# A change to a kernel

A Trainium2 kernel in raw Bass. Each change is traced through the code before it is run; then its result is given, and at the end why.

## The inputs

From the reference program:

~~~python
kernel_name = 'mk_cond_seq_d2_seqx_r4_d72e26'
~~~

The reference program's inputs, by name, type and shape:

~~~text
x: float32 [32, 256, 256]
cond_2048: float32 [32, 512]
mask_BxS_ff1: float32 [32, 256]
mask_BxS_ik0: int32 [32, 256]
L0_cond_norm_w: float32 [256]
L0_cond_norm_b: float32 [256]
L0_cond_q_w: float32 [256, 256]
L0_cond_q_b: float32 [256]
L0_cond_k_w: float32 [256, 256]
L0_cond_k_b: float32 [256]
L0_cond_v_w: float32 [256, 256]
L0_cond_v_b: float32 [256]
L0_cond_emb_w: float32 [512, 512]
L0_cond_emb_b: float32 [512]
L0_cond_sb_norm_w: float32 [256]
L0_cond_sb_norm_b: float32 [256]
L0_cond_out_w: float32 [256, 256]
L0_cond_out_b: float32 [256]
L1_cond_norm_scale: float32 [256]
L1_cond_norm_bias: float32 [256]
L1_cond_Wq: float32 [256, 256]
L1_cond_bq: float32 [256]
L1_cond_Wk: float32 [256, 256]
L1_cond_bk: float32 [256]
L1_cond_Wv: float32 [256, 256]
L1_cond_bv: float32 [256]
L1_cond_film_emb_W: float32 [512, 512]
L1_cond_film_emb_b: float32 [512]
L1_cond_film_norm_scale: float32 [256]
L1_cond_film_norm_bias: float32 [256]
L1_cond_film_out_W: float32 [256, 256]
L1_cond_film_out_b: float32 [256]
~~~

## The kernel

This version passes the check below. Parts that the changes do not touch are left out, as marked.

~~~python
from contextlib import ExitStack
import numpy as np
import concourse.bass as bass
from concourse import mybir
F32 = mybir.dt.float32
F32R = mybir.dt.float32r
I32 = mybir.dt.int32
ALU = mybir.AluOpType
ACT = mybir.ActivationFunctionType
AX = mybir.AxisListType
B = 32
T = 256
D = 256
# ... lines 14 to 24 left out
    "R1.6 S3.7 S2.0 S2.1 R1.7 S2.2 S2.3 S2.4 S2.5 S2.6 S2.7 S1.0 S1.1 S1.2 S1.3 S1.4 S1.5 S1.6 S1.7"
).split()
LOADS = (4, 2, 1, 5)
SHIFTS, MASKS = slice(3, 128, 32), slice(7, 128, 32)
TURNS = B + 5
# ... lines 30 to 35 stand in the diff
    return 16 * copies * (n // ring + 1)
def stage(t, i, lag):
    s = 8 * t + i - lag
    return s // 8, s % 8
def places():
    place, had, count, b = {}, {}, {"R": 0, "S": 0}, 0
    order = [(kind, *stage(t, int(i), LAG_M if kind == "R" else LAG_S)) for t in range(B) for kind, i in UNITS]
# ... lines 43 to 45 left out
    for kind, n, j in order:
        if not ok(n):
            continue
        count[kind] += 1
        if count["S"] == 0:
            b = 1 if count["R"] % 2 else 2
        elif kind == "S" and count["R"] == 8 * B:
            b = 0 if b == 1 else 1
        else:
            b = (b + 1) % 3
        place[kind, n, j] = b, had.get(b)
        had[b] = kind, n, j
    return place, had
# ... lines 59 to 64 stand in the diff
            return scope.enter_context(nc.sbuf_tensor("sb_" + name, shape, dt))
        def sem(name):
            return ctx.enter_context(nc.semaphore(name))
        psT = [ctx.enter_context(nc.psum_tensor(f"psT{i}", [128, 1024], F32)) for i in range(2)]
        psMM = ctx.enter_context(nc.psum_tensor("psM", [128, 1024], F32))
# ... lines 70 to 73 left out
        psX = ctx.enter_context(nc.psum_tensor("psX", [128, 512], F32))
        Woh = [sb(f"Woh{l}", [128, 2, D]) for l in range(2)]
        Wol = [sb(f"Wol{l}", [128, 2, D]) for l in range(2)]
        W0h, W0l = sb("W0h", [128, 3, 2, D]), sb("W0l", [128, 3, 2, D])
        W1h, W1l = sb("W1h", [128, 3, 2, D]), sb("W1l", [128, 3, 2, D])
        with ExitStack() as first:
            heads_of = [[sb(f"{c}s{i}", [128, 8, T], scope=first) for c in "QK"] for i in range(RING)]
            Qs, Ks = ([pair[w] for pair in heads_of] for w in range(2))
        later = [sb(f"v{i}", [128, 2, T]) for i in range(8 * RING)]
        Vp = [sb(f"Vp{i}", [128, 2, H, 17]) for i in range(RING)]
        ident = sb("ident", [128, 128])
        xt = [sb(f"xt{i}", [128, 2, D]) for i in range(2)]
        xn = sb("xn", [128, 2, D])
        xT = sb("xT", [128, 2, T])
        xT2 = sb("xT2", [128, 2, T])
        qp = [sb(f"qp{i}", [128, 2, 2, T]) for i in range(2)]
        yT = [sb(f"yT{i}", [128, 4, T]) for i in range(2)]
        yr = sb("yr", [128, 2, D])
        Yn = [sb(f"Yn{i}", [128, 4, 2, 2, 32]) for i in range(2)]
        rb = sb("rb", [128, 5, D])
        ob0, qb1, vb1, ob1 = (rb[:, r:r + 1, :].to_broadcast([128, 2, D]) for r in range(1, 5))
        vb = sb("vb", [128, 2, D])
# ... lines 96 to 102 left out
        rs = sb("rs", [128, 4])
        nm = sb("nm", [128, 4])
        rd = sb("rd", [128, H])
        rd2 = sb("rd2", [128, 4, 8])
        xT1 = [xT[:, :, :], xT2[:, :, :]]
# ... lines 108 to 122 left out
        xTl = [sb(f"xTl{i}", [128, 2, T]) for i in range(2)]
        with ExitStack() as first:
            EW = sb("EW", [128, 2, 4, 2 * D], scope=first)
        with ExitStack() as first:
            P = [sb(f"P{i}", [128, 1024], scope=first) for i in range(4)]
        last = [sb(f"w{i}", [128, 2, T]) for i in range(8)]
        with ExitStack() as first:
            W0 = sb("W0", [128, 3, 2, D], scope=first)
            W1 = sb("W1", [128, 3, 2, D], scope=first)
            Wo = [sb(f"Wo{l}", [128, 2, D], scope=first) for l in range(2)]
            cond_sb = sb("cond", [B, 2 * D], scope=first)
            tc = sb("tc", [128, 4, B], scope=first)
            fr, ones = (sb(n, [32, 2, T], scope=first) for n in ("fr", "ones"))
            sc = sb("sc", [128, 2, 2, B], scope=first)
            ev = sb("ev", [128, 2, 4, B], scope=first)
            es = sb("es", [128, 2, 2 * D], scope=first)
            sum4 = sb("sum4", [128, B], scope=first)
            mrow, mr2, mr3, keep = (sb(f"m{i}", [B, T], scope=first) for i in range(4))
            irow = sb("irow", [B, T], I32, scope=first)
# ... lines 142 to 147 stand in the diff
            return units.pop(0)
        y0 = [unit() for _ in range(3)]
        xr = [unit() for _ in range(3)]
        xb = [unit() for _ in range(2)]
        ub, th = ([[unit() for _ in range(2)], None] for _ in range(2))
# ... lines 153 to 161 left out
        R = [psT[0][:, 0:512], psT[0][:, 512:1024], psT[1][:, 0:512], psT[1][:, 512:1024],
             psM[0][:, :], psM[1][:, :], psY[:, :], psX[:, :]]
        r_qt, r_kt, r_o1, r_f1, r_k, r_tr = (R[b].rearrange("p (k t) -> p k t", k=2) for b in (2, 3, 4, 5, 6, 7))
        r_o0, r_kv = r_f1, r_k
        r_last = (R[7][:, 0:D], R[3][:, 0:D])
        r_qv = psT[0][:, :].rearrange("p (i w t) -> p i w t", i=2, w=2)
        Wqvh, Wqvl = (w[:, 0:3:2, :, :].rearrange("p w k n -> p k w n") for w in (W1h, W1l))
        apart = {("q", 0): R[0], ("k", 0): R[1], ("v", 0): R[2], ("q", 1): R[0], ("v", 1): R[1]}
        def home(what, n):
            return apart.get((what, n), psX[:, :])
        s_ld = [sem(f"s_ld{i}") for i in range(4)]
# ... lines 173 to 178 stand in the diff
        s_vm, s_vb, s_v = sem("s_vm"), sem("s_vb"), sem("s_v")
        s_sm, s_mx, s_cx, s_ct, s_cs = (sem(f"s_{n}") for n in ("sm", "mx", "cx", "ct", "cs"))
        s_cin = [sem(f"s_cin{i}") for i in range(2)]
        s_sT, s_ex, s_pv, s_ye, s_yt, s_yd, s_yr, s_y = (
            sem(f"s_{n}") for n in ("sT", "ex", "pv", "ye", "yt", "yd", "yr", "y"))
        s_yo = [sem(f"s_yo{i}") for i in range(2)]
        p_ve, p_pe, p_act, p_pool, p_mneg, p_film = (
            sem(f"p_{n}") for n in ("ve", "pe", "act", "pool", "mneg", "film"))
        p_fill, p_vb, s_cond = sem("p_fill"), sem("p_vb"), sem("s_cond")
        p_sum, p_zero = sem("p_sum"), sem("p_zero")
        s_md = sem("s_md")
        e_y0 = [sem(f"e_y0{i}") for i in range(3)]
        e_xr = [sem(f"e_xr{i}") for i in range(3)]
        e_kr = [sem(f"e_kr{i}") for i in range(2)]
        e_out = [sem(f"e_out{i}") for i in range(7)]
        (e_f0, e_f1, e_o0, e_o1, e_tr, e_k, e_qv, e_kt, e_qt, e_kv, e_y) = (
            sem(f"e_{n}") for n in ("f0", "f1", "o0", "o1", "tr", "k", "qv", "kt", "qt", "kv", "y"))
        (e_u0, e_u1, e_t0, e_t1, e_xn, e_xT, e_ke, e_kn, e_vk, e_qe, e_yn) = (
            sem(f"e_{n}") for n in ("u0", "u1", "t0", "t1", "xn", "xT", "ke", "kn", "vk", "qe", "yn"))
        (e_h0, e_h1, e_x1, e_st0, e_st1, e_xl, e_dq, e_mk, e_mq, e_bd, e_ken, e_yd, e_ob) = (
            sem(f"e_{n}") for n in ("h0", "h1", "x1", "st0", "st1", "xl", "dq", "mk", "mq", "bd", "ken", "yd",
                                    "ob"))
        e_hlast = sem("e_hlast")
        e_xb, e_xo, e_rs0, e_rs1, e_qs = (sem(f"e_{n}") for n in ("xb", "xo", "rs0", "rs1", "qs"))
        e_hh0, e_hh1, e_hl0, e_hl1, e_kd, e_kb, s_wo = (
            sem(n) for n in ("e_hh0", "e_hh1", "e_hl0", "e_hl1", "e_kd", "e_kb", "s_wo"))
# ... lines 205 to 212 left out
        def _(sp):
            def xload(n):
                sp.dma_start(xt[n % 2][:, :, :], x[n].rearrange("(k p) d -> p k d", p=128)).then_inc(s_x[n % 2], 16)
            def filled(i):
                for w, tile in enumerate((Qs[i], Ks[i])):
                    sp.dma_start(tile[3:128:4, :, :], ones[:, w:w + 1, :].to_broadcast([32, 8, T])).then_inc(p_fill, 16)
            xload(0)
# ... lines 220 to 226 left out
            xload(1)
            sp.dma_start(W0[:, 2, :, :], weights[:, 0, 2]).then_inc(s_lw[2], 16)
            sp.dma_start(rb[:, 0, :], rows[0:1, :].to_broadcast([128, D])).then_inc(s_ld[1], 16)
# ... lines 230 to 238 left out
            def others():
                sp.dma_start(W1[:, :, :, :], weights[:, 1, 0:3]).then_inc(s_ld[3], 16)
                sp.dma_start(diag[:, :], diag_d).then_inc(s_ld[3], 16)
                sp.dma_start(rb[:, 1:5, :], rows[1:5].rearrange("(a r) n -> a r n", a=1).to_broadcast([128, 4, D]))\
# ... lines 243 to 247 left out
            def parts(n, w):
# ... lines 249 to 251 left out
                if w:
                    for o in range(2):
                        sp.dma_start(dst[64 * o + 7:64 * o + 64:32, :, :],
                                     md[n].rearrange("c (a t) -> c a t", a=1).to_broadcast([2, 8, T])).then_inc(b, 16)
                else:
                    sp.dma_start(dst[SHIFTS, :, :], zero[:, :]).then_inc(b, 16)
                sp.wait_ge(s_hi, 2 * n + w + 1)
                for r in ((0, 2), (0, 1))[w]:
# ... lines 260 to 265 stand in the diff
            def ystore(n):
                sp.wait_ge(s_y, n + 1)
                sp.dma_start(yd[n], Yn[n % 2][:, :, :, :, :].rearrange("p a i k c -> p (a i k c)")).then_inc(s_yo[n % 2], 16)
            def load(n):
                if n >= 3:
                    sp.wait_ge(e_xb, n - 2)
                sp.dma_start(xr[n % 3], x[n].rearrange("(k p) d -> p k d", p=128)).then_inc(e_xr[n % 3], 16)
            def yload(n):
# ... lines 274 to 276 left out
                by_block = yd[n].rearrange("(b s) (a e) -> a s b e", s=32, a=4)
                tile = y0[n % 3].rearrange("p k t -> p (k t)").rearrange("p (b e) -> p b e", b=4)
                for q in range(4):
                    sp.dma_start(tile[32 * q:32 * q + 32, :, :], by_block[q]).then_inc(e_y0[n % 3], 16)
            def key_mask(n):
                if n >= 2:
                    sp.wait_ge(e_mk, n - 1)
                sp.dma_start(kr[n % 2][:, 0, :], nd[n:n + 1, :].to_broadcast([128, T])).then_inc(e_kr[n % 2], 16)
            def second(t):
# ... lines 286 to 292 left out
                        sp.wait_ge(e_ob, B + i)
                        sp.dma_start(out[B - 1, 128 * i:128 * i + 128, :], x1[(B - 1) % 7][:, i, :])\
                            .then_inc(e_out[(B - 1) % 7], 16)
                elif ok(t - 6):
                    n = t - 6
# ... lines 298 to 308 stand in the diff
                    parts(t, 0)
                if ok(t - 2):
# ... lines 311 to 316 stand in the diff
                    others()
                if t == 2:
                    sp.wait_ge(s_md, 32)
                if t == B:
                    for n in range(3):
# ... lines 322 to 335 left out
        def _(g):
# ... lines 337 to 339 left out
            def xnorm(n):
                g.wait_ge(s_st, 4 * n + 4)
                if n >= 1:
                    g.wait_ge(s_xn, n)
                k = slice(0, 2)
                g.tensor_scalar(ve[:, k], mv[:, k, 1], EPS, None, ALU.add).then_inc(s_rs, 1)
                g.wait_ge(s_rs, 3 * n + 1)
                g.tensor_tensor(rs[:, k], ve[:, k], ph[:, :], ALU.pow).then_inc(s_rs, 1)
                g.tensor_scalar(nm[:, k], mv[:, k, 0], -1.0, 0.0, ALU.mult, ALU.add).then_inc(s_rs, 1)
# ... lines 349 to 360 stand in the diff
                    g.wait_ge(s_y, n)
                k = slice(2, 4)
                g.tensor_scalar(ve[:, k], mv[:, k, 1], EPS, None, ALU.add).then_inc(s_yr, 1)
                g.wait_ge(s_yr, 3 * n + 1)
                g.tensor_tensor(rs[:, k], ve[:, k], ph[:, :], ALU.pow).then_inc(s_yr, 1)
                g.tensor_scalar(nm[:, k], mv[:, k, 0], -1.0, 0.0, ALU.mult, ALU.add).then_inc(s_yr, 1)
# ... lines 367 to 369 left out
                for k in range(2):
                    ins = g.tensor_scalar(Yn[n % 2][:, :, :, k, :].rearrange("p a i c -> p i a c"),
                                          yr[:, k, :].rearrange("p (i a c) -> p i a c", i=2, a=4),
                                          nm[:, 2 + k:3 + k], rs[:, 2 + k:3 + k], ALU.add, ALU.mult)
                ins.then_inc(s_y, 1)
            def split(n, w):
                g.wait_ge(s_qf, 2 * n + w + 1)
                g.tensor_scalar(qp[w][:, 0, :, :].bitcast(F32R), qp[w][:, 1, :, :], 1.0, 0.0, ALU.mult, ALU.add)\
                    .then_inc(s_hi, 1)
                g.wait_ge(s_hi, 2 * n + w + 1)
                g.tensor_tensor(qp[w][:, 1, :, :].bitcast(F32R), qp[w][:, 1, :, :], qp[w][:, 0, :, :], ALU.subtract)\
                    .then_inc(s_lo, 1)
            def csplit(n):
# ... lines 383 to 387 left out
                g.tensor_scalar(hi.bitcast(F32R), c, 1.0, 0.0, ALU.mult, ALU.add).then_inc(s_cx, 1)
                g.wait_ge(s_cx, 2 * n + 1)
                g.tensor_tensor(lo.bitcast(F32R), c, hi, ALU.subtract).then_inc(s_cx, 1)
            def vmask(n):
                if n == 0:
                    g.wait_ge(p_act, 1)
                g.wait_ge(s_vb, n + 1)
                if n >= RING:
                    g.wait_ge(s_pv, 4 * (n - RING) + 4)
                for k in range(2):
                    ins = g.tensor_scalar(Vp[n % RING][:, k, :, 0:16], vb[:, k, :].rearrange("p (h d) -> p h d", d=DH),
                                          mT[:, k, n:n + 1], 1.0, ALU.mult, ALU.mult)
                ins.then_inc(s_v, 1)
            g.wait_ge(p_pool, 2)
            xnorm(0)
# ... lines 403 to 406 left out
            def xb_(n):
# ... lines 408 to 412 left out
                g.tensor_tensor(xb[n % 2], xr[n % 3], ob0, ALU.add).then_inc(e_xb, 1)
            def rs_(n, l, used):
# ... lines 415 to 418 left out
                g.tensor_scalar(ve[:, k], mv[:, k, 1], EPS, None, ALU.add).then_inc(e_rs[l], 1)
                g.wait_ge(e_rs[l], 4 * n + 1)
                g.tensor_tensor(rs[:, k], ve[:, k], ph[:, :], ALU.pow).then_inc(e_rs[l], 1)
                g.wait_ge(e_rs[l], 4 * n + 2)
                g.tensor_tensor(ve[:, k], mv[:, k, 0], rs[:, k], ALU.mult).then_inc(e_rs[l], 1)
                g.wait_ge(e_rs[l], 4 * n + 3)
                g.tensor_scalar(nm[:, k], ve[:, k], -1.0, None, ALU.mult).then_inc(e_rs[l], 1)
            def last_rs(i):
# ... lines 427 to 429 left out
                g.tensor_scalar(ve[:, k], mv[:, k, 1], EPS, None, ALU.add).then_inc(e_rs1, 1)
                g.wait_ge(e_rs1, 4 * n + 2 * i + 1)
                g.tensor_tensor(rs[:, k], ve[:, k], ph[:, i:i + 1], ALU.pow).then_inc(e_rs1, 1)
            def xo_(n):
                g.wait_ge(e_xn, n + 1)
                g.tensor_tensor(x1[n % 7], x1[n % 7], ob1, ALU.add).then_inc(e_xo, 1)
            def kb_(n):
# ... lines 437 to 439 left out
                g.tensor_tensor(kb[:, 0, :], kx[:, :], bq[:, 4:6], ALU.add).then_inc(e_kb, 1)
                g.wait_ge(e_kb, 2 * n + 1)
                g.tensor_tensor(kb[:, 1, :], bq[:, 4:6], kb[:, 0, :], ALU.subtract).then_inc(e_kb, 1)
            def ken_(n):
# ... lines 444 to 446 left out
                for i in range(2):
                    ins = g.tensor_scalar(ken[:, i, :], ke[:, i, :], kd2[:, i:i + 1], 1.0, ALU.mult, ALU.mult)
                ins.then_inc(e_ken, 1)
            def hl_(n):
# ... lines 451 to 453 left out
                g.tensor_tensor(hl[1][n % 2].bitcast(F32R), hb[1][n % 2], hh[1][n % 2], ALU.subtract).then_inc(e_hl1, 1)
            def qs_(n):
                g.wait_ge(e_mq, n + 1)
                q4 = tq[n % 2].rearrange("p k (h d) -> p (k h) d", d=DH)
                g.tensor_tensor(q4, q4, qm[:, :].rearrange("p (h a) -> p h a", a=1).to_broadcast([128, 2 * H, DH]),
                                ALU.add).then_inc(e_qs, 1)
            def second(t):
# ... lines 461 to 468 left out
                    xo_(t - 1)
                if ok(t - 2):
                    ken_(t - 2)
                if ok(t - 5):
                    hl_(t - 5)
# ... lines 474 to 490 stand in the diff
            csplit(B - 1)
            g.wait_ge(s_sT, 8 * (B - 3))
            xb_(0)
            ynorm(B - 4)
            rs_(0, 0, e_xn)
# ... lines 496 to 533 left out
        def _(a):
            a.wait_ge(s_ld[0], 16 * LOADS[0])
            a.activation(ones[:, :, :].bitcast(F32R), fr[:, :, :], ACT.Identity)
            a.wait_ge(p_pe, 1)
            for k, dst in enumerate((mT, kT)):
                ins = a.activation(dst[:, :, :], psX[:, 2 * B * k:2 * B * k + 2 * B].rearrange("p (k b) -> p k b", k=2),
                                   ACT.Identity)
# ... lines 541 to 545 left out
                if G >= 4:
                    a.wait_ge(s_pv, (G - 4) // 2 + 1)
                a.activation(P[G % 4][:, :], pairs[place["S", n, g][0]][:, :], ACT.Exp).then_inc(s_ex, 1)
            def exps(t, i):
                n, g = stage(t, i, LAG_S)
# ... lines 551 to 561 stand in the diff
                    a.wait_ge(s_in[w][(n - 1) % RING], landed(n - 1, RING, (4, 5)[w]))
                for o in range(2):
                    ins = a.activation(qp[w][:, 1, o, :], home("qk"[w], n)[:, T * o:T * o + T], ACT.Identity,
                                       bias=bq[:, 2 * w + o:2 * w + o + 1])
                ins.then_inc(s_qf, 1)
            def cturned(n):
# ... lines 568 to 570 left out
                a.activation(ct[:, :].bitcast(F32R), psY[0:64, 0:128], ACT.Identity).then_inc(s_cs, 1)
            def yturn(n, half):
                a.wait_ge(s_pv, 4 * n + 2 * half + 2)
                if n >= 2:
                    a.wait_ge(s_yt, 2 * n - 2)
                a.activation(yT[n % 2][:, 2 * half:2 * half + 2, :], psY[:, :].rearrange("p (g t) -> p g t", g=2),
                             ACT.Identity).then_inc(s_ye, 1)
            def u_(n, l, src):
# ... lines 579 to 583 left out
                for d in range(2):
                    ins = a.activation(ub[l][n % 2][:, d, :], src[:, d, :], ACT.Identity,
# ... lines 586 to 589 left out
                if n >= 2:
                    a.wait_ge(e_h[l], n - 1)
                a.activation(th[l][n % 2], ub[l][n % 2], ACT.Tanh).then_inc(e_t[l], 1)
            def xn_(n):
                a.wait_ge(e_rs0, 4 * n + 4)
# ... lines 595 to 601 stand in the diff
                ins.then_inc(e_xn, 1)
            def yn_(n):
                a.wait_ge(e_rs1, 4 * n + 4)
                if n >= 2:
                    a.wait_ge(e_f1, n - 1)
                for i in range(2):
                    ins = a.activation(yn[n % 2][:, i, :], yr[:, i, :], ACT.Identity, bias=nm[:, 2 + i:3 + i],
                                       scale=rs[:, 2 + i:3 + i])
                ins.then_inc(e_yn, 1)
            def xT_(n):
# ... lines 612 to 615 left out
                a.activation(xT1[n % 2].bitcast(F32R), r_tr, ACT.Identity).then_inc(e_xT, 1)
# ... lines 617 to 624 left out
            def vk_(n):
# ... lines 626 to 628 left out
                for i in range(2):
                    ins = a.activation(vk[n % 2][:, i, :], r_qv[:, i, 1, :], ACT.Identity, scale=kT[:, i, n:n + 1])
                ins.then_inc(e_vk, 1)
            def hh_(n, l):
# ... lines 633 to 635 left out
                a.activation(hh[l][n % 2].bitcast(F32R), hb[l][n % 2], ACT.Identity).then_inc(e_hh[l], 1)
# ... lines 637 to 641 left out
            def kn_(n):
# ... lines 643 to 645 left out
                a.activation(kn[n % 2], r_kt, ACT.Identity).then_inc(e_kn, 1)
# ... lines 647 to 672 left out
            def last_u(d):
                a.wait_ge(e_f1, B)
                a.wait_ge(e_h1, B - 2)
                a.activation(ub[1][last][:, d, :], r_f1[:, d, :], ACT.Identity, bias=FB[:, 1, d, B - 1:B],
# ... lines 677 to 681 left out
            def last_hh(d):
                a.wait_ge(e_h1, B + d)
                a.wait_ge(e_o1, B - 2)
                a.activation(hh[1][last][:, d, :].bitcast(F32R), hb[1][last][:, d, :], ACT.Identity)\
                    .then_inc(e_hh1, 1)
            def biases(w):
                a.wait_ge(p_pe, 2 + w)
                a.wait_ge(s_ld[1], 16 * LOADS[1])
                for c in range(2 * w, 2 * w + 2):
                    ins = a.activation(bq[:, c:c + 1], psM[w][:, c % 2:c % 2 + 1], ACT.Identity, bias=col[:, 0, 4 + c:5 + c])
                ins.then_inc(p_act, 1)
                a.wait_ge(p_act, 2 + w)
            def embedded(l):
                a.wait_ge(p_pe, 6 + l)
                a.activation(es[:, l, :], psT[0][:, 512 * l:512 * l + 512], ACT.Identity).then_inc(p_act, 1)
            def gathered():
                a.wait_ge(p_pe, 9)
                a.activation(ev[:, :, :, :], psT[0][:, 0:8 * B].rearrange("p (l o b) -> p l o b", l=2, o=4), ACT.Identity)
                for o in range(2):
                    a.activation(bq[:, 4 + o:5 + o], psT[0][:, 256 + o:257 + o], ACT.Identity,
                                 bias=col[:, 1, 6 + o:7 + o])
                    ins = a.activation(bq[:, 6 + o:7 + o], psT[0][:, 258 + o:259 + o], ACT.Identity,
                                       bias=col[:, 1, 16 + o:17 + o])
                ins.then_inc(p_act, 1)
            for t in range(B):
# ... lines 707 to 715 left out
                if ok(t - 4):
                    yturn(t - 4, 0)
# ... lines 718 to 727 left out
                if ok(t - 4):
                    yturn(t - 4, 1)
# ... lines 730 to 743 left out
            yturn(B - 4, 0)
            exponents(B - 4, 7)
            exponents(B - 3, 0)
            yturn(B - 4, 1)
# ... lines 748 to 752 left out
            yturn(B - 3, 0)
# ... lines 754 to 758 left out
            yturn(B - 3, 1)
# ... lines 760 to 765 left out
            yturn(B - 2, 0)
# ... lines 767 to 776 left out
            yturn(B - 2, 1)
# ... lines 778 to 782 left out
            yturn(B - 1, 0)
# ... lines 784 to 789 left out
            yturn(B - 1, 1)
# ... lines 791 to 840 left out
        def _(v):
            def stats(n, k):
                if k == 0:
                    v.wait_ge(s_x[n % 2], landed(n, 2))
                    if n >= 1:
                        v.wait_ge(s_xn, n)
                v.bn_stats(st[:, k, :], xt[n % 2][:, k, :]).then_inc(s_st, 1)
                v.wait_ge(s_st, 4 * n + 2 * k + 1)
                v.bn_aggr(mv[:, k, :], st[:, k, :]).then_inc(s_st, 1)
            v.memset(psY[:, T:2 * T], 0.0).then_inc(p_zero, 1)
            stats(0, 0)
            stats(0, 1)
# ... lines 853 to 855 left out
            v.tensor_scalar(keep[:, :], mr3[:, :], -1.0, 1.0, ALU.mult, ALU.add).then_inc(p_mneg, 1)
            v.wait_ge(p_mneg, 2)
            v.tensor_scalar(mr3[:, :], mr3[:, :], NEG, None, ALU.mult).then_inc(p_mneg, 1)
            v.tensor_scalar(mr2[:, :], mrow[:, :], -1.0, 1.0, ALU.mult, ALU.add).then_inc(p_ve, 1)
            v.wait_ge(p_ve, 1)
            v.tensor_scalar(mr2[:, :], mr2[:, :], -1000000.0, None, ALU.mult).then_inc(p_ve, 1)
# ... lines 862 to 864 left out
            v.tensor_tensor(mp[:, 1, :].bitcast(F32R), mr2[:, :], mp[:, 0, :], ALU.subtract).then_inc(p_ve, 1)
            def first_weight(n):
                v.wait_ge(s_lw[n], 16)
                for k in range(2):
                    ins = v.tensor_scalar(W0h[:, n, k, :].bitcast(F32R), W[0][n][:, k, :], col[:, 0, k:k + 1], None,
                                          ALU.mult)
                ins.then_inc(s_w0, 1)
                v.wait_ge(s_w0, 2 * n + 1)
                for k in range(2):
                    ins = v.scalar_tensor_tensor(W0l[:, n, k, :].bitcast(F32R), W[0][n][:, k, :], col[:, 0, k:k + 1],
                                                 W0h[:, n, k, :], ALU.mult, ALU.subtract)
# ... lines 876 to 878 left out
            def film(m):
                if m < 2:
                    v.wait_ge(p_act, 7)
                    for d in range(2):
                        v.tensor_scalar(sc[:, m, d, :], ev[:, m, d, :], col[:, m, 8 + d:9 + d], 1.0, ALU.add, ALU.add)\
                            .then_inc(p_film, 1)
                elif m < 6:
                    l, d = divmod(m - 2, 2)
                    v.wait_ge(p_film, 6)
                    v.tensor_scalar(FA[:, l, d, :], sc[:, l, d, :], col[:, l, 12 + d:13 + d], 0.5, ALU.mult, ALU.mult)\
                        .then_inc(p_film, 1)
                    v.scalar_tensor_tensor(FB[:, l, d, :], sc[:, l, d, :], col[:, l, 14 + d:15 + d], ev[:, l, 2 + d, :],
                                           ALU.mult, ALU.add).then_inc(p_film, 1)
                elif m < 8:
                    v.wait_ge(p_film, 14)
                    for d in range(2):
                        v.tensor_scalar(FB[:, m - 6, d, :], FB[:, m - 6, d, :], col[:, m - 6, 10 + d:11 + d], 0.5, ALU.add,
                                        ALU.mult).then_inc(p_film, 1)
# ... lines 897 to 901 left out
            def second_weight(n, part, k):
                if part == 0:
                    v.tensor_scalar(W1h[:, n, k, :].bitcast(F32R), W[1][n][:, k, :], col[:, 1, k:k + 1], None, ALU.mult)\
                        .then_inc(s_w1, 1)
                else:
                    v.wait_ge(s_w1, 4 * n + 2)
                    v.scalar_tensor_tensor(W1l[:, n, k, :].bitcast(F32R), W[1][n][:, k, :], col[:, 1, k:k + 1],
                                           W1h[:, n, k, :], ALU.mult, ALU.subtract).then_inc(s_w1, 1)
            def out_weight(l, m):
                if m == 0:
                    v.tensor_copy(Woh[l][:, :, :].bitcast(F32R), Wo[l][:, :, :]).then_inc(s_wo, 1)
                else:
                    v.wait_ge(s_wo, 3 * l + 1)
                    v.tensor_tensor(Wol[l][:, m - 1, :].bitcast(F32R), Wo[l][:, m - 1, :], Woh[l][:, m - 1, :],
                                    ALU.subtract).then_inc(s_wo, 1)
            def for_later(m):
                if m < 10:
                    film(m)
                elif m < 22:
                    second_weight((m - 10) // 4, (m - 10) // 2 % 2, m % 2)
                elif m < 28:
# ... lines 923 to 927 left out
                scores = pairs[place["R", n, j][0]][:, :].rearrange("p (k t) -> p k t", k=4)
                v.tensor_reduce(cm[n % 2][:, 4 * j:4 * j + 4], scores, AX.X, ALU.max, negate=True).then_inc(s_mx, 1)
            def xlow(n):
                v.wait_ge(s_xT, n + 1)
                if n >= 1:
# ... lines 933 to 938 stand in the diff
                    v.wait_ge(p_vb, 1)
                else:
                    v.wait_ge(s_v, n)
                v.tensor_tensor(vb[:, :, :], home("v", n).rearrange("p (k d) -> p k d", k=2),
                                rb[:, 0:1, :].to_broadcast([128, 2, D]), ALU.add).then_inc(s_vb, 1)
            def divide(n, k):
                v.wait_ge(s_yt, 2 * n + k + 1)
                if n >= 1:
                    v.wait_ge(s_y, n)
                ps = psY[:, :].rearrange("p (h d) -> p h d", d=32)
                v.reciprocal(rd[:, :], ps[:, :, 16]).then_inc(s_yd, 1)
                v.wait_ge(s_yd, 8 * n + 4 * k + 1)
                v.tensor_tensor(yr[:, k, :].rearrange("p (h d) -> p h d", d=DH), ps[:, :, 0:16],
                                rd[:, :].rearrange("p (h a) -> p h a", a=1).to_broadcast([128, H, DH]),
                                ALU.mult).then_inc(s_yd, 1)
# ... lines 954 to 965 left out
            def h_(n, l):
# ... lines 967 to 969 left out
                v.scalar_tensor_tensor(hb[l][n % 2], th[l][n % 2], 1.0, ub[l][n % 2], ALU.add, ALU.mult)\
                    .then_inc(e_h[l], 1)
            def x1_(n):
# ... lines 973 to 976 left out
                v.tensor_tensor(x1[n % 7], r_o0, xb[n % 2], ALU.add).then_inc(e_x1, 1)
# ... lines 978 to 995 left out
            def xl_(n):
# ... lines 997 to 1000 left out
                v.tensor_tensor(xTl[n % 2][:, :, :].bitcast(F32R), r_tr, xT1[n % 2], ALU.subtract).then_inc(e_xl, 1)
            def dk_(n):
# ... lines 1003 to 1006 left out
                for i in range(2):
                    ins = v.tensor_tensor_reduce(km[:, i, :], r_k[:, i, :], kr[n % 2][:, 0, :], 1.0, 2.0 * NEG, ALU.add,
# ... lines 1009 to 1015 left out
            def bd_(n):
# ... lines 1017 to 1019 left out
                for f in range(2):
                    ins = v.scalar_tensor_tensor(BD[:, 2 * (n % 2) + f, 0:128], r_kv[:, f, 0:128], bq[:, 6 + f:7 + f],
                                                 diag[:, :], ALU.add, ALU.mult)
                ins.then_inc(e_bd, 1)
            def yd_(n):
# ... lines 1025 to 1032 left out
                v.tensor_tensor(yr[:, :, :].rearrange("p i (f h e) -> p (i f) h e", f=2, e=DH),
                                ps[:, :, 0:128].rearrange("p c (h e) -> p c h e", e=DH),
                                rd2[:, :, :].rearrange("p c (h a) -> p c h a", a=1).to_broadcast([128, 4, 8, DH]),
                                ALU.mult).then_inc(e_yd, 1)
            def hl_(n):
# ... lines 1038 to 1040 left out
                v.tensor_tensor(hl[0][n % 2].bitcast(F32R), hb[0][n % 2], hh[0][n % 2], ALU.subtract).then_inc(e_hl0, 1)
            def ob_(n):
                v.wait_ge(e_o1, n + 1)
                v.wait_ge(e_xo, n + 1)
                v.tensor_tensor(x1[n % 7], r_o1, x1[n % 7], ALU.add).then_inc(e_ob, 1)
            last = (B - 1) % 2
            def last_yd(i):
# ... lines 1048 to 1053 left out
                v.tensor_tensor(yr[:, i, :].rearrange("p (f h e) -> p f h e", f=2, e=DH),
                                ps[:, c, 0:128].rearrange("p c (h e) -> p c h e", e=DH),
                                rd2[:, c, :].rearrange("p c (h a) -> p c h a", a=1).to_broadcast([128, 2, 8, DH]),
                                ALU.mult).then_inc(e_yd, 1)
# ... lines 1058 to 1064 left out
            def last_yn():
# ... lines 1066 to 1068 left out
                for i in range(2):
                    ins = v.tensor_scalar(yn[n % 2][:, i, :], yr[:, i, :], mv[:, 2 + i, 0:1], rs[:, 2 + i:3 + i],
                                          ALU.subtract, ALU.mult)
                ins.then_inc(e_yn, 1)
            def last_h(d):
                v.wait_ge(e_t1, B + d)
                v.wait_ge(e_o1, B - 2)
                v.scalar_tensor_tensor(hb[1][last][:, d, :], th[1][last][:, d, :], 1.0, ub[1][last][:, d, :], ALU.add,
                                       ALU.mult).then_inc(e_h1, 1)
            def last_hl(d):
                v.wait_ge(e_hh1, B + d)
                v.wait_ge(e_o1, B - 2)
                v.scalar_tensor_tensor(hl[1][last][:, d, :].bitcast(F32R), hb[1][last][:, d, :], 1.0,
                                       hh[1][last][:, d, :], ALU.mult, ALU.subtract).then_inc(e_hlast, 1)
            def last_ob(i):
# ... lines 1084 to 1086 left out
                v.tensor_tensor(x1[n % 7][:, i, :], r_last[i], x1[n % 7][:, i, :], ALU.add).then_inc(e_ob, 1)
            def dq_(n):
# ... lines 1089 to 1091 left out
                v.tensor_tensor(tq[n % 2], r_qv[:, :, 0, :], qb1, ALU.add).then_inc(e_dq, 1)
# ... lines 1093 to 1132 left out
            def first_turn():
                first_weight(1)
                stats(1, 0)
                stats(1, 1)
                v.wait_ge(s_rs, 6)
                v.wait_ge(s_xtr, 1)
                for k in range(2):
                    ins = v.tensor_scalar(xn[:, k, :], xt[1][:, k, :], mv[:, k, 0:1], rs[:, k:k + 1],
                                          ALU.subtract, ALU.mult)
                ins.then_inc(s_xn, 1)
                first_weight(2)
                v.wait_ge(p_pe, 4)
                v.tensor_tensor(rb[:, 0, :], rb[:, 0, :], psY[:, 0:256], ALU.add).then_inc(p_vb, 1)
            def swish():
                v.tensor_reduce(sum4[:, :], ident[:, :].rearrange("p (j b) -> p b j", j=4), AX.X, ALU.add)\
                    .then_inc(p_sum, 1)
                v.wait_ge(p_act, 4)
                v.scalar_tensor_tensor(cT[:, :, :], tc[:, :, :], 1.0, psY[:, 0:4 * B].rearrange("p (k b) -> p k b", k=4),
                                       ALU.add, ALU.mult).then_inc(p_film, 1)
                v.wait_ge(p_film, 1)
                v.tensor_scalar(cT[:, :, :], cT[:, :, :], 0.5, None, ALU.mult).then_inc(p_film, 1)
            for t in range(B):
                if t == 3:
                    v.wait_ge(p_pe, 8)
                    v.tensor_tensor(rb[:, 2, :], rb[:, 2, :], psT[0][:, 512:768], ALU.add).then_inc(p_ve, 1)
                maxima(t, 0)
# ... lines 1159 to 1171 stand in the diff
                    swish()
                maxima(t, 3)
# ... lines 1174 to 1192 stand in the diff
            ystats(B - 5, 1)
            reduce(B - 2, 6)
            reduce(B - 2, 7)
            reduce(B - 1, 0)
            reduce(B - 1, 1)
            divide(B - 4, 0)
# ... lines 1199 to 1203 left out
            divide(B - 4, 1)
# ... lines 1205 to 1209 left out
            divide(B - 3, 0)
# ... lines 1211 to 1220 left out
            divide(B - 3, 1)
# ... lines 1222 to 1225 left out
            divide(B - 2, 0)
            ystats(B - 2, 0)
            divide(B - 2, 1)
# ... lines 1229 to 1231 left out
            divide(B - 1, 0)
            ystats(B - 1, 0)
            divide(B - 1, 1)
# ... lines 1235 to 1295 left out
        def _(pe):
# ... lines 1297 to 1307 left out
            def turned(dst, src):
                for a in range(2):
                    for b in range(2):
                        ins = pe.transpose(dst[:, a, 128 * b:128 * b + 128], src[b][:, 128 * a:128 * a + 128],
# ... lines 1312 to 1337 left out
            for n, src in enumerate((mrow, keep)):
                for k in range(2):
                    c = 2 * B * n + B * k
                    ins = pe.transpose(psX[:, c:c + B], src[:, 128 * k:128 * k + 128], ident[0:B, 0:B])
            ins.then_inc(p_pe, 1)
            pe.wait_ge(p_act, 1)
            def freed_pair(kind, n, j):
                b, before = place[kind, n, j]
# ... lines 1346 to 1372 left out
            def for_maxima(n, j):
# ... lines 1374 to 1376 left out
                if 8 * n + j == 0:
                    pe.wait_ge(s_vb, 1)
# ... lines 1379 to 1385 left out
            def values(n, gr, free=False):
# ... lines 1387 to 1391 left out
                elif gr == 0 and n >= 1:
                    pe.wait_ge(s_yd, 8 * n - 2)
                elif gr == 0:
                    pe.wait_ge(s_cs, 2)
                elif gr == 2:
                    pe.wait_ge(s_ye, 2 * n + 1)
                for m in range(2):
                    for j in range(4):
                        Pj = P[(8 * n + 2 * gr + j // 2) % 4]
                        c0, y0 = 512 * (j % 2) + 256 * m, T * (gr % 2)
                        ins = pe.matmul(psY[32 * j:32 * j + 17, y0:y0 + T], Vp[n % RING][:, m, 4 * gr + j, :],
                                        Pj[:, c0:c0 + 256], start=(m == 0), stop=(m == 1))
                ins.then_inc(s_pv, 1)
            def cturn(n, free=False):
# ... lines 1406 to 1408 left out
                elif n >= 2:
                    pe.wait_ge(s_ye, 2 * n - 2)
                elif n >= 1:
# ... lines 1412 to 1414 left out
            def yturn(n, k, free=False):
                if free or not ok(n + 2):
                    pe.wait_ge(s_ye, 2 * n + 2)
                if free:
                    pass
                elif k == 1:
                    pe.wait_ge(s_yd, 8 * n + 2)
                elif ok(n + 2):
                    pe.wait_ge(s_cs, n + 3)
                for q in range(4):
                    ins = pe.transpose(psY[:, 128 * q:128 * q + 128], yT[n % 2][:, q, 128 * k:128 * k + 128],
                                       ident[:, :])
                ins.then_inc(s_yt, 1)
            def xturn(n):
                pe.wait_ge(s_xn, n + 1)
                if n == 2:
                    pe.wait_ge(s_qf, 4)
                elif n >= 3:
                    pe.wait_ge(s_vb, n)
                for d in range(2):
                    for k in range(2):
                        ins = pe.transpose(psX[:, 256 * d + 128 * k:256 * d + 128 * k + 128],
                                           xn[:, k, 128 * d:128 * d + 128], ident[:, :])
                ins.then_inc(s_xtr, 1)
# ... lines 1439 to 1444 stand in the diff
                    pe.wait_ge(s_w0, 2 * w + 2)
                for o in range(2):
                    ins = product(home("qk"[w], n)[:, 256 * o:256 * o + 256], (W0h[:, w, :, :], W0l[:, w, :, :]), (xT, xT2), o=o)
                ins.then_inc(s_qm, 1)
            def vals(n):
                if n >= 1:
                    pe.wait_ge(s_qf, 2 * n + 2)
                else:
                    pe.wait_ge(s_w0, 6)
                for k in range(2):
                    dst = home("v", n)[:, 256 * k:256 * k + 256]
                    ins = product(dst, (xT, xT2), (W0h[:, 2, :, :], W0l[:, 2, :, :]), o=k)
                ins.then_inc(s_vm, 1)
            def o0_(n):
                if n == 0:
                    kind, m, i = at_last[2]
                    pe.wait_ge(s_mx if kind == "R" else s_ex, 8 * m + i + 1)
# ... lines 1462 to 1465 left out
                elif n >= 1:
                    pe.wait_ge(e_x1, n)
                natural(r_o0, 0, n).then_inc(e_o0, 1)
            def k_(n):
# ... lines 1470 to 1475 left out
                elif n >= 1:
# ... lines 1477 to 1480 left out
            def qv_(n):
# ... lines 1482 to 1484 left out
                elif n >= 1:
# ... lines 1486 to 1547 left out
            def tr_(n):
                if n == 0:
                    pe.wait_ge(s_vb, B)
# ... lines 1551 to 1553 left out
                turned(r_tr, [xn[:, i, :] for i in range(2)]).then_inc(e_tr, 1)
# ... lines 1555 to 1601 left out
            def embeddings(step):
# ... lines 1603 to 1608 left out
                elif step == 1:
                    pe.wait_ge(s_vb, 2)
                    embed(1).then_inc(p_pe, 1)
                elif step == 2:
# ... lines 1613 to 1617 left out
                elif step == 3:
                    pe.wait_ge(p_act, 6)
                    gather(1)
                    column(psT[0][:, 258:260], 1, 2).then_inc(p_pe, 1)
                else:
                    pe.wait_ge(p_act, 6)
                    row(psT[0][:, 512:768], 1, 0).then_inc(p_pe, 1)
            for t in range(B):
# ... lines 1626 to 1632 stand in the diff
                if t == 3:
                    embeddings(3)
                if ok(t - 4):
                    values(t - 4, 0)
                    values(t - 4, 1)
# ... lines 1638 to 1656 left out
                if t in RAMP:
# ... lines 1658 to 1663 left out
                if ok(t) and t not in RAMP:
                    qk(t, 1)
                if t == 0:
                    second_column()
                if ok(t - 4):
                    yturn(t - 4, 0)
# ... lines 1670 to 1678 stand in the diff
                if t == 2:
                    embeddings(4)
            for_maxima(B - 2, 3)
            scored(B - 4, 4)
            for_maxima(B - 2, 4)
# ... lines 1684 to 1703 left out
            yturn(B - 4, 0, True)
# ... lines 1705 to 1716 left out
            yturn(B - 4, 1, True)
# ... lines 1718 to 1737 left out
            yturn(B - 3, 0, True)
# ... lines 1739 to 1748 left out
            yturn(B - 3, 1, True)
# ... lines 1750 to 1756 left out
            yturn(B - 2, 0, True)
# ... lines 1758 to 1760 left out
            yturn(B - 2, 1, True)
# ... lines 1762 to 1767 left out
            yturn(B - 1, 0, True)
            pe.wait_ge(s_yd, 8 * (B - 1) + 2)
            yturn(B - 1, 1, True)
# ... lines 1771 to 1816 left out
def packed(inputs):
    w = [by_d(layer(inputs, 0, "q_w k_w")) + layer(inputs, 0, "v_w out_w"), layer(inputs, 1, "Wq Wk Wv film_out_W")]
    w = np.stack([np.stack([np.asarray(a).reshape(2, 128, D) for a in ws]) for ws in w])
# ... lines 1820 to 1824 left out
    fill = np.zeros((2, 16, 2, T), np.float32)
    fill[:, 1::8, 0] = fill[:, 0::8, 1] = 1.0
    r = np.stack([np.asarray(a) for a in layer(inputs, 0, "v_b out_b") + layer(inputs, 1, "bq bv film_out_b")])
    return {
        "weights": np.ascontiguousarray(w.transpose(3, 0, 1, 2, 4)),
        "emb": np.ascontiguousarray(e.reshape(2, 4, 128, 2 * D).transpose(2, 0, 1, 3)),
# ... lines 1831 to 1834 left out
        "fill": fill.reshape(32, 2, T),
    }
def kernel(**inputs):
# ... lines 1838 to 1845 left out
    for name, a in (given | packed(inputs)).items():
        a = np.ascontiguousarray(a)
        arrays[f"in_{name}"] = a
        args.append(nc.dram_tensor(f"in_{name}", a.shape, mybir.dt.from_np(a.dtype), kind="ExternalInput").ap())
    args.append(nc.dram_tensor("out_0", (B, T, D), F32, kind="ExternalOutput").ap())
# ... lines 1851 to 1853 left out
~~~

## The check

Each version is built for the chip and then run in the instruction-level simulator with its race detector on. The run must end, and the outputs must be finite and agree with the reference within bounds. A version can fail by a data race, a semaphore race, a deadlock, NaN or inf, wrong values, a read of memory that it has not written, or a refusal by the build. The simulator fills memory that was never written with NaN and refuses most reads of bytes that still belong to an earlier tile.

## Change 1, to the kernel above

~~~diff
--- before.py
+++ after.py
@@ -30,6 +30,7 @@
 ROUNDS = B + 6
 EARLY = 2
 RAMP = (2, 3)
+BY_BLOCK = 6
 def ok(n):
     return 0 <= n < B
 def landed(n, ring, copies=1):
@@ -59,6 +60,7 @@
 def kernel_body(nc, x, cond, mask_f, mask_i, weights, emb, cols, rows, ident_d, diag_d, fill, out):
     md = nc.dram_tensor("mask_parts", (B, 2, T), F32, kind="Internal").ap()
     nd = nc.dram_tensor("key_mask", (B, T), F32, kind="Internal").ap()
+    xnd = nc.dram_tensor("x_normed", (B, 128, 2 * D), F32, kind="Internal").ap()
     yd = nc.dram_tensor("y_normed", (B, 128, 2 * D), F32, kind="Internal").ap()
     with ExitStack() as ctx:
         def sb(name, shape, dt=F32, scope=ctx):
@@ -142,6 +144,8 @@
             mp = sb("mp", [B, 2, T], scope=first)
         own = [sb(f"u{i}", [128, 2, T]) for i in range(13)]
         yF = [sb(f"yF{i}", [128, 2, T]) for i in range(2)]
+        xs = sb("xs", [128, 4, 2, 2, 32])
+        xB, xF = (sb(n, [128, 2, T]) for n in ("xB", "xF"))
         W = [[w[:, n, :, :] for n in range(3)] + [Wo[l][:, :, :]] for l, w in enumerate((W0, W1))]
         units = [u[:, :, :] for u in own + later + last]
         def unit():
@@ -173,6 +177,7 @@
         s_x = [sem(f"s_x{i}") for i in range(2)]
         s_st, s_rs, s_xn, s_xtr, s_xT, s_xl = (sem(f"s_{n}") for n in ("st", "rs", "xn", "xtr", "xT", "xl"))
         s_w0, s_w1 = sem("s_w0"), sem("s_w1")
+        s_nd, s_nb, s_xf = sem("s_nd"), sem("s_nb"), sem("s_xf")
         s_lw = [sem(f"s_lw{i}") for i in range(3)]
         s_qm, s_qf, s_hi, s_lo = (sem(f"s_{n}") for n in ("qm", "qf", "hi", "lo"))
         s_in = [[sem(f"s_{c}in{i}") for i in range(RING)] for c in "qk"]
@@ -260,6 +265,17 @@
                     sp.dma_start(dst[r:128:4, :, :], qp[w][:, 0, :, :]).then_inc(b, 16)
                 sp.wait_ge(s_lo, 2 * n + w + 1)
                 sp.dma_start(dst[1 + w:128:4, :, :], qp[w][:, 1, :, :]).then_inc(b, 16)
+            def nstore(n):
+                sp.wait_ge(s_xn, n + 1)
+                sp.dma_start(xnd[n], xs[:, :, :, :, :].rearrange("p a i k c -> p (a i k c)")).then_inc(s_nd, 16)
+            def nblocks(n):
+                sp.wait_ge(s_nd, 16 * (n - BY_BLOCK + 1))
+                if n > BY_BLOCK:
+                    sp.wait_ge(s_xf, n - BY_BLOCK)
+                by_block = xnd[n].rearrange("(b s) (a e) -> a s b e", s=32, a=4)
+                tile = xB[:, :, :].rearrange("p k t -> p (k t)").rearrange("p (b e) -> p b e", b=4)
+                for q in range(4):
+                    sp.dma_start(tile[32 * q:32 * q + 32, :, :], by_block[q]).then_inc(s_nb, 16)
             def c_in(n):
                 sp.wait_ge(s_cs, n + 1)
                 sp.dma_start(Qs[n % RING][SHIFTS, :, :], ct[:, :]).then_inc(s_cin[n % 2], 16)
@@ -298,11 +314,16 @@
                     sp.wait_ge(e_ob, n + 1)
                     sp.dma_start(out[n].rearrange("(k p) d -> p k d", p=128), x1[n % 7]).then_inc(e_out[n % 7], 16)
             for t in range(TURNS):
-                if ok(t + 2):
+                if ok(t + 2) and t < BY_BLOCK - 1:
                     sp.wait_ge(s_xn, t + 1)
                     xload(t + 2)
+                if ok(t + 3) and t >= BY_BLOCK - 1:
+                    sp.wait_ge(s_xn, t + 2)
+                    xload(t + 3)
                 if ok(t - 5):
                     ystore(t - 5)
+                if ok(t + 2) and t + 2 > BY_BLOCK:
+                    nstore(t + 2)
                 if t < RING:
                     sp.wait_ge(p_fill, 32 * t + 32)
                 if ok(t):
@@ -311,6 +332,12 @@
                     c_in(t - 2)
                 if ok(t):
                     parts(t, 1)
+                if t + 2 == BY_BLOCK:
+                    sp.wait_ge(s_xn, t + 2)
+                    xload(t + 3)
+                    nstore(t + 2)
+                if ok(t + 2) and t + 2 >= BY_BLOCK:
+                    nblocks(t + 2)
                 if t + 1 < RING:
                     filled(t + 1)
                 if t == 0:
@@ -349,12 +376,23 @@
                 if n == 1:
                     return
                 g.wait_ge(s_rs, 3 * n + 3)
-                if n >= 1:
+                if n > BY_BLOCK:
+                    g.wait_ge(s_nd, 16 * (n - BY_BLOCK))
+                elif 1 <= n < BY_BLOCK:
                     g.wait_ge(s_xtr, n)
                 for k in range(2):
-                    ins = g.tensor_scalar(xn[:, k, :], xt[n % 2][:, k, :], nm[:, k:k + 1], rs[:, k:k + 1],
-                                          ALU.add, ALU.mult)
+                    if n < BY_BLOCK:
+                        ins = g.tensor_scalar(xn[:, k, :], xt[n % 2][:, k, :], nm[:, k:k + 1], rs[:, k:k + 1],
+                                              ALU.add, ALU.mult)
+                    else:
+                        ins = g.tensor_scalar(xs[:, :, :, k, :].rearrange("p a i c -> p i a c"),
+                                              xt[n % 2][:, k, :].rearrange("p (i a c) -> p i a c", i=2, a=4),
+                                              nm[:, k:k + 1], rs[:, k:k + 1], ALU.add, ALU.mult)
                 ins.then_inc(s_xn, 1)
+            def xlow(n):
+                g.wait_ge(s_xT, n + 1)
+                g.wait_ge(s_vm, n)
+                g.tensor_tensor(xT2[:, :, :].bitcast(F32R), xF[:, :, :], xT[:, :, :], ALU.subtract).then_inc(s_xl, 1)
             def ynorm(n):
                 g.wait_ge(s_yd, 8 * n + 8)
                 if n >= 1:
@@ -474,17 +512,23 @@
                 if ok(t - 3):
                     rs_(t - 3, 1, e_yn)
             for t in range(B):
+                if t >= BY_BLOCK:
+                    xlow(t)
                 if ok(t - 5):
                     ynorm(t - 5)
                 if ok(t - 2):
                     csplit(t - 2)
                 if ok(t - 1):
                     vmask(t - 1)
-                if ok(t + 1):
+                if t + 1 < BY_BLOCK:
                     xnorm(t + 1)
+                elif ok(t + 2):
+                    xnorm(t + 2)
                 if ok(t):
                     split(t, 0)
                     split(t, 1)
+                if t + 2 == BY_BLOCK:
+                    xnorm(t + 2)
             ynorm(B - 5)
             csplit(B - 2)
             vmask(B - 1)
@@ -551,11 +595,15 @@
                 if ok(n):
                     exponents(n, g)
             def xturned(n):
-                a.wait_ge(s_xtr, n + 1)
+                if n < BY_BLOCK:
+                    a.wait_ge(s_xtr, n + 1)
+                    src = psX[:, :].rearrange("p (k t) -> p k t", k=2)
+                else:
+                    a.wait_ge(s_xf, n - BY_BLOCK + 1)
+                    src = xF[:, :, :]
                 if n >= 1:
                     a.wait_ge(s_vm, n)
-                a.activation(xT[:, :, :].bitcast(F32R), psX[:, :].rearrange("p (k t) -> p k t", k=2),
-                             ACT.Identity).then_inc(s_xT, 1)
+                a.activation(xT[:, :, :].bitcast(F32R), src, ACT.Identity).then_inc(s_xT, 1)
             def qk(n, w):
                 a.wait_ge(s_qm, 2 * n + w + 1)
                 if n >= 1:
@@ -595,7 +643,7 @@
                 if n >= 1:
                     a.wait_ge(e_tr, n)
                 else:
-                    a.wait_ge(s_xtr, B)
+                    a.wait_ge(s_xtr, BY_BLOCK)
                 for i in range(2):
                     ins = a.activation(xn[:, i, :], x1[n % 7][:, i, :], ACT.Identity, bias=nm[:, i:i + 1],
                                        scale=rs[:, i:i + 1])
@@ -933,6 +981,13 @@
                     v.wait_ge(s_vm, n)
                 v.tensor_tensor(xT2[:, :, :].bitcast(F32R), psX[:, :].rearrange("p (k t) -> p k t", k=2),
                                 xT[:, :, :], ALU.subtract).then_inc(s_xl, 1)
+            def xturn(n):
+                v.wait_ge(s_nb, 64 * (n - BY_BLOCK + 1))
+                if n > BY_BLOCK:
+                    v.wait_ge(s_xl, n)
+                v.transpose(xF[:, :, :].rearrange("p i t -> p (i t)").rearrange("p (q b s) -> p b q s", q=4, b=4),
+                            xB[:, :, :].rearrange("p k t -> p (k t)").rearrange("p (b q c) -> p b q c", b=4, q=4))\
+                    .then_inc(s_xf, 1)
             def vbias(n):
                 v.wait_ge(s_vm, n + 1)
                 if n == 0:
@@ -1159,13 +1214,15 @@
                 if t in RAMP:
                     xlow(t)
                 maxima(t, 1)
-                if ok(t) and t not in RAMP:
+                if t < BY_BLOCK and t not in RAMP:
                     xlow(t)
                 if t == 0:
                     first_turn()
                 maxima(t, 2)
-                if t >= 1 and ok(t + 1):
+                if 1 <= t < BY_BLOCK - 1:
                     stats(t + 1, 0)
+                elif t >= BY_BLOCK - 1 and ok(t + 2):
+                    stats(t + 2, 0)
                 if ok(t - 5):
                     ystats(t - 5, 1)
                 if t == 1:
@@ -1174,19 +1231,28 @@
                 if t >= 4:
                     for_later(t - 4)
                 maxima(t, 4)
-                if t >= 1 and ok(t + 1):
+                if 1 <= t < BY_BLOCK - 1:
                     stats(t + 1, 1)
+                elif t >= BY_BLOCK - 1 and ok(t + 2):
+                    stats(t + 2, 1)
                 maxima(t, 5)
                 maxima(t, 6)
                 if ok(t - 4):
                     divide(t - 4, 0)
                 maxima(t, 7)
+                if t >= BY_BLOCK:
+                    divide(t - 4, 1)
+                if t + 1 >= BY_BLOCK and ok(t + 1):
+                    xturn(t + 1)
                 if ok(t - 4):
                     ystats(t - 4, 0)
                 if ok(t):
                     vbias(t)
-                if ok(t - 4):
+                if ok(t - 4) and t < BY_BLOCK:
                     divide(t - 4, 1)
+                if t + 2 == BY_BLOCK:
+                    stats(t + 2, 0)
+                    stats(t + 2, 1)
             reduce(B - 2, 3)
             reduce(B - 2, 4)
             reduce(B - 2, 5)
@@ -1439,6 +1505,8 @@
             def qk(n, w):
                 if w == 0:
                     pe.wait_ge(s_xl, n + 1)
+                    if n >= BY_BLOCK:
+                        pe.wait_ge(s_vb, n)
                 elif n >= 2:
                     pe.wait_ge(s_qf, 2 * n + 1)
                 if n == 0:
@@ -1626,7 +1694,7 @@
                 rowmax(t, 0)
                 rowmax(t, 1)
                 scores(t, 0)
-                if ok(t):
+                if t < BY_BLOCK:
                     xturn(t)
                 if t == 2:
                     embeddings(1)
@@ -1670,9 +1738,10 @@
                 rowmax(t, 7)
                 scores(t, 6)
                 scores(t, 7)
-                if ok(t):
-                    vals(t)
-                if ok(t - 4):
+                if t >= BY_BLOCK:
+                    yturn(t - 4, 1)
+                vals(t)
+                if 4 <= t < BY_BLOCK:
                     yturn(t - 4, 1)
                 if t == 1:
                     embeddings(0)
~~~

### Trace

1. The diff, hunk by hunk.
- Constants and DRAM: `BY_BLOCK = 6` and DRAM tensor `xnd`.
- SBUF: `xs` (2 KiB per partition), `xB` and `xF` (2 KiB each). Semaphores: `s_nd`, `s_nb`, `s_xf`.
- SP: `nstore` and `nblocks`, `xload` shifted one turn ahead from t = 5, a special group at t = 4.
- Pool: `xnorm` writes `xs` for n >= 6. A Pool `xlow` writes `xT2`. `xnorm` runs two ahead.
- ACT: `xturned` takes `xF` for n >= 6. `xn_(0)` waits `s_xtr` 6.
- Vector: new `xturn`, `xlow` only for t < 6, `stats` two ahead. `divide(t - 4, 1)` moves ahead of `ystats(t - 4, 0)` for t >= 6.
- PE: `qk` waits `s_vb`, `xturn` only for t < 6, and `yturn(t - 4, 1)` precedes `vals(t)` for t >= 6.

2. Does the new layout give the transpose? `xs[p,a,i,k,c]` holds x[128k+p, 128i+32a+c]. `by_block[q]` puts rows 32b+s on partition 32q+s at column 128b+64i+32k+c. Each 32x32 block (s, c) becomes (c, s), and the output view `(q b s)` places it at 128(2i+k)+32b+s. So `xF[32a+c, i, 128k+32b+s]` is x[128k+32b+s, 128i+32a+c]. That is the form `psX` had. Block transposes of 32x32 in SBUF are what the Trainium skill's VectorE page grants the engine.

3. Are the statistics produced in order? Vector: `stats(0)`, `stats(1)`, then t = 1..4 gives 2..5. The end of t = 4 gives 6, t = 5 gives 7, and t = 29 gives 31. Pool: `xnorm(0)`, t = 0..4 gives 1..5, the end of t = 4 gives 6, t = 5 gives 7. `stats(n, 0)` waits `s_xn` n, so `mv` is free. The two series match and `s_st` stays at four per n.

4. Are `xt` slots reloaded safely? SP at t = 4 waits `s_xn` 5 and loads 6 into slot 0. It then waits `s_xn` 6 and loads 7 into slot 1. At t = 5 it waits 7 and loads 8. Each slot's last reader is `xnorm(n - 2)`, which those counts cover.

5. `xs` reuse: `xnorm(7)` waits `s_nd` 16, which only `nstore(6)` can supply. `nstore(7)` waits `s_xn` 8, so two stores never share the count in flight. `nblocks(7)` waits `s_nd` 32 and `s_xf` 1, so `xB` has been read by `xturn(6)`. The four DMAs make 64, and `xturn(n)` waits 64(n-5). A full count means landed data, as the Trainium skill's DMA page says.

6. `xF` reuse: `xturn(7)` waits `s_xl` 7, which is Pool `xlow(6)`, and that in turn waited for ACT's `s_xT` 7. Both readers are covered. `xT2` is written after `s_vm` n, when `vals(n - 1)` has finished. All operands on Pool are in SBUF. `qk(6, 0)` now waits `s_vb` 6, which frees `psX` after `vbias(5)`, standing in for the removed `xturn` wait.

7. Can SP stop itself at t = 4 or 5? `nstore(6)` waits for Pool's `xnorm(6)`, after `split(4, 1)`, and for `stats(6)` at the end of Vector's t = 4. That work needs `vals(4)`, and parts of head 4 were issued before the block. From the tail, which resumes at `reduce(B - 2, 3)`, the maxima lag is 13. So `maxima(5, 4)` concerns head 3, stage 7, loaded at t = 3. No circle is visible there.

8. Now the moved `divide`. Its lines: `v.wait_ge(s_yt, 2 * n + k + 1)`, then `v.reciprocal(...).then_inc(s_yd, 1)`, then `v.wait_ge(s_yd, 8 * n + 4 * k + 1)`, then the product with `.then_inc(s_yd, 1)`. Each call gives two increments. The waits presume a fixed place in the sequence: k = 0 begins at 8n, k = 1 at 8n + 4. Who supplies counts 8n + 3 and 8n + 4?

9. In the passing order the loop runs `divide(t - 4, 0)`, `maxima(t, 7)`, `ystats(t - 4, 0)`, `vbias(t)`, `divide(t - 4, 1)`. After `divide(n, 0)` the count is 8n + 2, and the reciprocal of k = 1 must be the fifth. The two in between must come from `ystats(n, 0)`. Its body is left out, but other users agree: `ynorm` waits `8 * n + 8`, PE `values(n, 0)` waits `8 * n - 2` (six of head n-1), PE `yturn` with k = 1 waits `8 * n + 2`. The tail likewise prints `divide(B - 2, 0)`, `ystats(B - 2, 0)`, `divide(B - 2, 1)`.

10. Turn t = 4 and 5 keep the old position, since `ok(t - 4) and t < BY_BLOCK` holds. Heads 0 and 1 then count normally. In t = 6, `ystats(1, 1)` brings `s_yd` to 16. `divide(2, 0)` adds one, waits 17, adds one: 18. `maxima(6, 7)` follows. Then `if t >= BY_BLOCK: divide(t - 4, 1)` runs: its reciprocal makes 19, and the next instruction waits for `8*2 + 4 + 1` = 21.

11. Could something else raise it by two? The only source of 19 and 20 in the old order is `ystats(2, 0)`, which now stands behind the waiting instruction on the same Vector stream, after `xturn(7)`. No printed line on another engine increments `s_yd`. The printed hunk leaves `divide` and its constants unchanged. Vector stops at t = 6 with 19 against 21.

12. What follows: `xturn(7)` never runs, `s_xf` stays at 1, ACT waits at `xturned(7)`, SP waits in `nblocks(8)` for `s_xf` 2, and `vbias(6)` is never issued, so Pool waits at `vmask(6)`. All engines drain into waits.

13. The rest, briefly. `yturn(2, 1)` on PE ahead of `vals(6)` waits `s_yd` 18, which is met, so that swap alone is harmless. `xn_(0)` waiting `s_xtr` 6 matches six PE turns. The extra 6 KiB of SBUF cannot be totalled, because allocations are left out.

14. Weighing: the data path and the ring waits of the new route close. The stop at `s_yd` 21 is certain on every schedule, comes in turn 6, and no race precedes it in the printed lines. The remaining uncertainty is the unseen body of `ystats` and the space total. The forecast is a deadlock.

Verdict before the run: it deadlocks (chance of passing: 4 in 100).

### Result

The version deadlocked.

~~~text
DeadlockException: Deadlock detected!
simulate(): machine quiescent with 41 timeline(s) still parked — deadlock:
  Core 0: DVE waits for an instruction of its own.
  Core 0: DVE is stuck at I-6961 (TensorTensor, kernel.py:1006): s_yd (Sem147) is 19 and must be >= 21. DVE I-6961 (TensorTen
~~~

## Trying a fix

Steps 8 to 11 found this fault: DVE's `TensorTensor` I-6961 is the product of `divide(2, 1)`, whose wait needs `s_yd` 21. It reads 19, because the two missing increments belong to `ystats(2, 0)`, placed behind it. The message is cut after these numbers.

~~~diff
--- before.py
+++ after.py
@@ -1241,10 +1241,10 @@
                     divide(t - 4, 0)
                 maxima(t, 7)
+                if ok(t - 4):
+                    ystats(t - 4, 0)
                 if t >= BY_BLOCK:
                     divide(t - 4, 1)
                 if t + 1 >= BY_BLOCK and ok(t + 1):
                     xturn(t + 1)
-                if ok(t - 4):
-                    ystats(t - 4, 0)
                 if ok(t):
                     vbias(t)
~~~

With `ystats(2, 0)` first, the count goes from 18 to 20, the reciprocal makes 21, and the product runs; every later head counts alike. `xturn` and the early `divide` keep their places before `vbias`, and PE supplies `s_yt` before `vals`. No space is added. The risk is a second fault from turn 6 on, or a left-out wait in the tail, which the stop hid. The ring waits recounted from the printed lines close, so a pass is likelier. Chance of passing: 82 in 100.

The patched version passed the check.

The run confirms that `s_yd` reaches the waited counts and that no second fault or tail wait was hidden, on the simulator only, since the patched version was not run on a chip. The patch cures the fault. It gives up the place of `divide(t - 4, 1)` ahead of `ystats(t - 4, 0)`; `xturn(t + 1)` now also follows `ystats(t - 4, 0)`, from t = 5 on. The other hunks passed together, none tested alone.

## Why change 1 failed

The rule that decides the case comes from the code: a wait cannot be met by an increment issued behind it on its own queue. Before the change, the order of the calls in the loop protected the same wait lines, with `ystats(t - 4, 0)` ahead of `divide(t - 4, 1)`.

A chip would hang as well (not run). The VectorE queue is strict FIFO, and the Trainium skill's page on debugging hangs lists unsatisfiable semaphore waits as a cause.

The trace in hindsight. The forecast was right, and by the real cause. Steps 8 to 11 decided it. Step 9 inferred the two increments of `ystats`, whose body is left out, from printed waits; the message and the pass of the patched version bear the inference out.

Step 12 is false in "Pool waits at `vmask(6)`". In t = 7 Pool first meets `xlow(7)`, which waits `s_xT` 8. `xturned(7)` would supply that, but it waits `s_xf` 2 while the count is 1. Pool stops there, before `vmask(6)`.

Step 7 found no early circle, partly over unprinted lines. The pass of the patched version settles that doubt, and step 13's space doubt too.

To carry over. When instructions that wait on fixed counts of a shared semaphore are reordered on one engine, recount that semaphore at the moved wait, including increments by the helper it was moved past.
